# A change to a kernel

A Trainium2 kernel in raw Bass. Each change is traced through the code before it is run; then its result is given, and at the end why.

## The inputs

From the reference program:

~~~python
kernel_name = 'mk_adaln_d1_jaxref_r8_d2fa8e'
~~~

The reference program's inputs, by name, type and shape:

~~~text
L0_attn_x: float32 [2, 512, 256]
L0_attn_w_qkv: float32 [256, 768]
L0_attn_w_o: float32 [256, 256]
L0_attn_dw1: float32 [256, 1, 4, 128]
L0_attn_qkw: float32 [1, 4, 128, 4, 16]
L0_attn_dd_w: float32 [256, 1, 64]
L0_ffn_router_w: float32 [256, 8]
L0_ffn_gate_w: float32 [8, 256, 256]
L0_ffn_up_w: float32 [8, 256, 256]
L0_ffn_down_w: float32 [8, 256, 256]
L0_ffn_shared_gate_w: float32 [256, 256]
L0_ffn_shared_up_w: float32 [256, 256]
L0_ffn_shared_down_w: float32 [256, 256]
L0_c: float32 [2, 256]
L0_wmod: float32 [256, 1536]
~~~

## The kernel

This version passes the check below. Parts that the changes do not touch are left out, as marked.

~~~python
import concourse.bass as bass
from concourse import mybir
from contextlib import ExitStack, contextmanager
P = 128
F32 = mybir.dt.float32
BF16 = mybir.dt.bfloat16
ALU = mybir.AluOpType
ACT = mybir.ActivationFunctionType
AX = mybir.AxisListType
MASKED = 1e30
class Done:
    def __init__(self, sem):
        self.sem, self.base, self.n = sem, 0, 0
    def mark(self, ins, by=1):
        ins.then_inc(self.sem, by)
# ... lines 16 to 21 left out
        self.base, self.n = self.base + self.n + var * per, 0
        return saved
    def leave(self, saved, times, per):
        assert self.n == per, (self.n, per)
        self.base, self.n = saved[0], saved[1] + times * per
def adaln_layer(nc, x, w_qkv, w_oT, dw1, qkw, dd_w, router_w, gate_w, up_w, down_w,
                shared_gate, shared_up, shared_down, cT, wmod, slots_in, slots_out, out):
    BT, D = x.shape
# ... lines 30 to 32 left out
    TI = T // P
    KT = D // P
    C, _, M4 = qkw.shape
    N = M4 // 4
    HD = D // N
    R = 2
    G = N // 4
    E = router_w.shape[1]
    F = gate_w.shape[2]
    NSLOT = slots_in.shape[0] // P
    EW = KT * 2 * F + (F // P) * D
# ... lines 44 to 46 left out
    TRK = [P * (TI * s - s * (s - 1) // 2) for s in range(TI + 1)]
    assert D == 256 and N == 16 and C == 4 and TI == 4 and F == D and E == 8
    assert NSLOT * P >= BT + E * (P - 1) and NSLOT % 4 == 0
    with ExitStack() as ctx:
        def sb(name, shape, dt=F32):
            return ctx.enter_context(nc.sbuf_tensor(name, shape, dt))
        def sem(name):
            return ctx.enter_context(nc.semaphore(name))
        bank = [ctx.enter_context(nc.psum_tensor(f"bank{i}", [P, 512], F32)) for i in range(8)]
        xs = sb("xs", [P, NT, D])
        mod = sb("mod", [P, B, 6 * D])
        ident = sb("ident", [P, P])
        ident_b = sb("ident_b", [P, P], BF16)
        mask_b = sb("mask_b", [P, P], BF16)
        ones = sb("ones", [P, P])
        stats = sb("stats", [P, NT, 6])
        mean_var = sb("mean_var", [P, NT, 2])
        nw = sb("nw", [P, 3, 64])
        rstd = sb("rstd", [P, NT])
        rrms = sb("rrms", [P, 64])
        early = sb("early", [P, KT * 3 * D + KT * C * P])
        wqkv_s = early[:, 0:KT * 3 * D].rearrange("p (k n) -> p k n", k=KT)
        dw1_s = early[:, KT * 3 * D:].rearrange("p (k n) -> p k n", k=KT)
        qkw_s = sb("qkw_s", [P, C, M4])
        ddw_s = sb("ddw_s", [P, KT, 64])
        woT_s = sb("woT_s", [P, KT, D])
        c_s = sb("c_s", [P, KT * B])
# ... lines 74 to 79 stand in the diff
            n = shape[0] * shape[1]
            cut[0] += n
            return big[:, cut[0] - n:cut[0]].rearrange("p (a b) -> p a b", a=shape[0])
        V = part(NT, D)
        QK = part(NT, 2 * D)
        QT = part(KT, T)
        KTr = part(KT, T)
        QW = part(R * KT, T)
        KW = part(R * KT, T)
        assert cut[0] <= E * EW
        QC = sb("QC", [P, G, T])
        KC = sb("KC", [P, G, T])
        HQ = sb("HQ", [P, R, TRI[TI]])
        HK = sb("HK", [P, R, TRK[TI]])
        Hp = early[:, :].rearrange("p (r n) -> p r n", r=R)
        O = sb("O", [P, TI, D])
        VK = sb("VK", [P, TI, N, 2, HD])
        QCg = sb("QCg", [P, T])
        KCg = sb("KCg", [P, T])
        Wq2 = sb("Wq2", [P, TI, R, 4])
        Wk2 = sb("Wk2", [P, TI, R, 4])
        DG = sb("DG", [P, 2, TI, R, 2, P])
        late4 = sb("late4", [P, 4096])
        Hk = late4[:, 0:R * TRK[TI]].rearrange("p (r n) -> p r n", r=R)
# ... lines 104 to 106 left out
        XH = [Xf[:, 0:TRI[TI]], late4[:, R * TRK[TI]:R * TRK[TI] + TRI[TI]]]
        Y = sb("Y", [P, 2, T])
        YT = [Y[:, 1, 2 * P:3 * P], Y[:, 1, 0:2 * P], Xf[:, TRI[TI]:TRI[TI] + 3 * P], Y[:, 0, :]]
        hT = sb("hT", [P, 2, KT, P])
        ZT = [Y[:, 1, 3 * P:4 * P], late4[:, R * TRK[TI] + TRI[TI]:], Xf[:, TRI[TI] + 3 * P:TRI[TI] + 6 * P],
              hT[:, :, :, :].rearrange("p a k t -> p (a k t)")]
        PT = sb("PT", [P, 2, T])
        rowmin = sb("rowmin", [P, 4])
        rowsum = sb("rowsum", [P, 4])
        rsum = sb("rsum", [P, 4])
        w1r = sb("w1r", [P, TI, R])
        ou = sb("ou", [P, 2, D])
        c_rows = [Y[:, i // 2, D + P * (i % 2):D + P * (i % 2) + P] for i in range(KT * B)]
        RD = sb("RD", [P, 2 * TI, P])
        h = Y[:, :, 0:D]
        late = DG[:, 1, :, :, :, :].rearrange("p a b c d -> p (a b c d)")
        gl = late[:, 0:1024].rearrange("p (a n) -> p a n", a=2)
        gh = late[:, 1024:2048].rearrange("p (a c t) -> p a c t", a=2, c=C)
        wmod_s = [QC[:, :, :].rearrange("p a b -> p (a b)")[:, 0:6 * D],
                  KC[:, :, :].rearrange("p a b -> p (a b)")[:, 0:6 * D]]
# ... lines 127 to 132 stand in the diff
        back = stackv[:, NT * D:2 * NT * D].rearrange("p (t d) -> p t d", d=D)
        zeros = stackv[:, 3 * 1024:3 * 1024 + D]
        RING = 4
        slot_x = sq.rearrange("p (r d) -> p r d", r=RING)
        slot_y = PT[:, :, :].rearrange("p a (b d) -> p (a b) d", d=D)
        slot_xT = O[:, 0:2, :].rearrange("p s (k t) -> p s k t", k=KT)
        rl = sb("rl", [P, NT, E])
        rbest = sb("rbest", [P, NT])
        rone = sb("rone", [P, NT, E])
        rone_b = sb("rone_b", [P, NT, E], BF16)
        ones_b = sb("ones_b", [P, P], BF16)
        rank = sb("rank", [P, NT, E])
        eio = sb("eio", [P, E])
        rw_s = sb("rw_s", [P, KT, E])
        before = sb("before", [P, P], BF16)
        start_of = sb("start_of", [P, NT])
        below = sb("below", [P, E, E])
        slot_no = sb("slot_no", [P, NSLOT])
# ... lines 151 to 153 left out
        slot_expert = sb("slot_expert", [P, NSLOT], mybir.dt.int32)
        row_f = sb("row_f", [P, NT])
        row_of = sb("row_of", [P, NT], mybir.dt.uint32)
        d_x, d_c, d_wm, d_w, d_out = (sem(n) for n in ("d_x", "d_c", "d_wm", "d_w", "d_out"))
        d_zero, d_gu, d_shared, d_scatter = sem("d_zero"), sem("d_gu"), sem("d_shared"), sem("d_scatter")
        d_rows = [sem("d_rows0"), sem("d_rows1")]
        d_slot = [sem(f"d_slot{i}") for i in range(RING)]
        d_y = [sem(f"d_y{i}") for i in range(RING)]
        d_back = [sem(f"d_back{i}") for i in range(NT)]
        dve_done, pool_done = sem("dve_done"), sem("pool_done")
        dve_step, pe_step, pool_step = sem("dve_step"), sem("pe_step"), sem("pool_step")
        pool_ready, ones_ready = sem("pool_ready"), sem("ones_ready")
        c_exp, c_ready, mod_mm, mod_copied = (sem(n) for n in ("c_exp", "c_ready", "mod_mm", "mod_copied"))
        var_ready, root_ready = sem("var_ready"), sem("root_ready")
        h_ready, hT_mm, hT_ready = sem("h_ready"), sem("hT_mm"), sem("hT_ready")
        dwh_mm, g_sq, g_arg, g_tanh, g_ready = (sem(n) for n in ("dwh_mm", "g_sq", "g_arg", "g_tanh", "g_ready"))
        qkv_mm, proj_mm, proj_copied, qkv_copied = sem("qkv_mm"), sem("proj_mm"), sem("proj_copied"), sem("qkv_copied")
        stack_ready, stack_mm, stack_act, stack_dve = (sem(n) for n in ("stack_ready", "stack_mm", "stack_act", "stack_dve"))
# ... lines 172 to 179 stand in the diff
        hp_mm, hp_ready, hv_mm = sem("hp_mm"), sem("hp_ready"), sem("hv_mm")
        o_ready, oT_mm, oT_ready, ao_mm, x1_ready = (sem(n) for n in ("o_ready", "oT_mm", "oT_ready", "ao_mm", "x1_ready"))
        n2_ready, m2_ready = sem("n2_ready"), sem("m2_ready")
        h2_ready, h2_mm, h2_T, r_mm, r_max = (sem(n) for n in ("h2_ready", "h2_mm", "h2_T", "r_mm", "r_max"))
        half_ready, one_ready, rank_mm, rows_scaled, route_ready, slot_known = (
            sem(n) for n in ("half_ready", "one_ready", "rank_mm", "rows_scaled", "route_ready", "slot_known"))
        xT_mm, xT_ready, y_ready, zeros_ready = sem("xT_mm"), sem("xT_ready"), sem("y_ready"), sem("zeros_ready")
        gu_mm, th_ready, hm_ready, hmT_mm, hmT_ready, dn_mm, dn_read, out_ready = (
            sem(n) for n in ("gu_mm", "th_ready", "hm_ready", "hmT_mm", "hmT_ready", "dn_mm", "dn_read", "out_ready"))
        C_LOGIT, C_PT, C_HP, C_ONE, C_E, C_X1 = 16, 8, 8, 1, 2, 1
        STEPS = 4 * TI
# ... lines 191 to 198 stand in the diff
            return k % TI, k // TI % 4
        @contextmanager
        def counted(done, loop, times, per):
            with loop as var:
                saved = done.enter(var, per)
                yield var
                done.leave(saved, times, per)
        def run_groups(fori, step, lag):
            for k in range(lag):
                step(0, k, False)
            with fori(0, G - 1) as g:
                for k in range(lag, STEPS + lag):
                    step(g, k, False)
            for k in range(lag, STEPS + lag):
                step(G - 1, k, True)
        def run_tiles(fori, step, lag):
            for t in range(lag):
                step(0, t, False)
# ... lines 217 to 226 left out
        def weight(b, t, c, r, head):
            flat = W[:, :, :].rearrange("p t w -> p (t w)")
            return flat[:, bass.ds(b * (TI * C * M4) + head + (t * C * M4 + c * M4 + r * N), 1)]
        def weights_of(tile):
            return W[:, bass.ds(tile, 1), :].rearrange("p a (c i n) -> p (a c) i n", c=C, i=4)
        def expert_weights(base, e=None):
            if e is None:
                w = base
            else:
                w = base[:, bass.ds(e * EW, EW)]
            return (w[:, 0:2 * KT * F].rearrange("p (k n) -> p k n", k=KT),
                    w[:, 2 * KT * F:EW].rearrange("p (k n) -> p k n", k=F // P))
# ... lines 239 to 247 left out
        def there(j, last):
            return j >= -NT and (j < RING or not last)
        block = ctx.enter_context(nc.Block())
        @block.sync
        def _(sp):
# ... lines 253 to 272 left out
            def load_rows(b, g, p):
                sp.wait_ge(logit_read, (b * G + g) * STEPS + (8 * p + 8 - STEPS + C_LOGIT))
                for dst, src in ((QCg, QC), (KCg, KC)):
                    sp.dma_start(dst[64 * p:64 * p + 64, :], src[64 * p:64 * p + 64, bass.ds(g, 1), :].rearrange("q a t -> q (a t)")).then_inc(d_rows[p], 16)
            with sp.Fori(0, B - 1) as b:
                sp.wait_ge(stack_act, (b + 1) * 4 * TI)
                with sp.Fori(0, G) as g:
# ... lines 280 to 282 left out
            with sp.Fori(0, EARLY // 2) as g:
                for p in range(2):
                    load_rows(B - 1, g, p)
                    sp.wait_ge(hk_mm, B * 8)
                    sp.wait_ge(hk_copied, B * 8)
                    sp.wait_ge(vk_ready, NT)
                    e = g * 2 + p
                    load_expert(big[:, bass.ds(e * EW, EW)], *(w[bass.ds(e, 1)].rearrange("a k n -> (a k) n") for w in (gate_w, up_w, down_w)), d_gu)
            with sp.Fori(EARLY // 2, G) as g:
                for p in range(2):
                    load_rows(B - 1, g, p)
            sp.wait_ge(pv_mm, B * G * STEPS + C_E)
            for e in range(EARLY, E):
                load_expert(big[:, e * EW:(e + 1) * EW], gate_w[e], up_w[e], down_w[e], d_gu)
            load_expert(shared_s, shared_gate, shared_up, shared_down, d_shared)
            for r in range(RING):
                sp.sem_inc(d_y[r], 16)
# ... lines 300 to 308 left out
        def _(pool):
            pool.memset(ident[:, :], 0.0)
# ... lines 311 to 313 left out
            for m in (ident, ident_b):
                pool.affine_select(out=m[:, :], in_=m[:, :], compare_op=ALU.not_equal, fill=1.0,
                                   base=0, pattern=[[-1, P]], channel_multiplier=1)
            pool.affine_select(out=mask_b[:, :], in_=mask_b[:, :], compare_op=ALU.is_ge, fill=MASKED,
                               base=0, pattern=[[-1, P]], channel_multiplier=1)
            pool.memset(zeros, 0.0).then_inc(zeros_ready, 1)
            pool.memset(before[:, :], 1.0)
            pool.memset(ones_b[:, :], 1.0)
            pool.memset(below[:, :, :], 1.0).then_inc(pool_done, 1)
            pool.wait_ge(pool_done, 2)
            pool.affine_select(out=before[:, :], in_=before[:, :], compare_op=ALU.is_ge, fill=0.0,
                               base=-1, pattern=[[1, P]], channel_multiplier=-1)
            pool.affine_select(out=below[:, :, :], in_=below[:, :, :], compare_op=ALU.is_ge, fill=0.0,
                               base=-1, pattern=[[1, E], [-1, E]], channel_multiplier=0)
            pool.iota(start_of[:, :], pattern=[[P, NT]], base=0, channel_multiplier=0,
                      allow_small_or_imprecise_dtypes=True)
            pool.iota(slot_no[:, :], pattern=[[1, NSLOT]], base=0, channel_multiplier=0,
                      allow_small_or_imprecise_dtypes=True)
            pool.iota(eio[:, :], pattern=[[1, E]], base=0, channel_multiplier=0,
                      allow_small_or_imprecise_dtypes=True).then_inc(pool_ready, 1)
# ... lines 334 to 339 stand in the diff
                pool.wait_ge(x1_ready, b * TI + C_X1)
                for t in range(TI):
                    tile = b * TI + t
                    k3 = QK[:, tile, D:2 * D].rearrange("p (n h) -> p n h", n=N)
                    kc = stack[2].rearrange("p (n u h) -> p n u h", n=N, u=2)
                    if t > 0:
                        pool.wait_ge(stack_mm, tile * 5 - 4 + STACKS.index(2))
                    pool.sem_inc(pool_step, 1)
                    pool.tensor_copy(kc[:, :, 0, :], k3)
                    pool.tensor_tensor(kc[:, :, 1, :], k3, bc(DD[:, tile, N:2 * N], 2, HD), ALU.mult).then_inc(k_ready, 1)
                    if t > 0:
                        pool.wait_ge(stack_mm, tile * 5 - 4 + STACKS.index(4))
                    pool.sem_inc(pool_step, 1)
                    pool.tensor_copy(stack[4], QK[:, tile, :]).then_inc(k_ready, 1)
                pool.wait_ge(stack_act, (b + 1) * 4 * TI)
                pool.wait_ge(stack_dve, (b + 1) * TI)
                def copy_factors(g, p):
                    pool.wait_ge(logit_read, (b * G + g) * STEPS + (8 * p + 8 - STEPS + C_LOGIT))
                    pool.sem_inc(pool_step, 1)
                    for dst, c in ((Wq2, 0), (Wk2, 1)):
                        src = W[:, bass.ds(b * TI, TI), bass.ds(g * 4 + (c * M4 + 2 * N + 2 * p), N + 2)]
                        for r in range(R):
                            ins = pool.tensor_copy(dst[:, :, r, 2 * p:2 * p + 2], src[:, :, r * N:r * N + 2])
                    ins.then_inc(w2_ready, 1)
                def diagonals(g, p, s):
                    pool.wait_ge(w2_ready, (b * G + g) * 2 + (p + 1))
                    pool.tensor_tensor(DG[:, p, s, :, :, :], bc(bc(ident[:, :], 1, 2), 1, R),
# ... lines 367 to 373 stand in the diff
                        t, m = at(k)
                        y = YT[t][:, 0:P * (t + 1)]
# ... lines 376 to 387 stand in the diff
                        if i == 0:
                            pool.wait_ge(vk_ready, (b + 1) * TI)
                            pool.wait_ge(logit_read, (b + 1) * G * STEPS - 8 + C_LOGIT)
                        pool.tensor_tensor(VW[:, s, r, :].rearrange("p (n h) -> p n h", n=N), VK[:, s, :, 0, :],
                                           bc(weights_of(b * TI + s)[:, 3, 2 + r, :], 2, HD), ALU.mult).then_inc(vw_ready, 1)
                    def sum_diagonal(k):
# ... lines 394 to 401 stand in the diff
                        sum_diagonal(k - D_LAG)
                    if last and 8 + D_LAG <= k < 8 + D_LAG + TI * R:
                        value_factors(k - 8 - D_LAG)
                run_groups(pool.Fori, step, D_LAG)
            for t in range(NT):
                pool.wait_ge(m2_ready, t + 1)
                pool.tensor_tensor(rows[:, t, :], rows[:, t, :], mod[:, t // TI, 3 * D:4 * D], ALU.add).then_inc(h2_ready, 1)
            pool.wait_ge(route_ready, 1)
            for t in range(NT):
                pool.wait_ge(rows_scaled, t + 1)
                pool.indirect_dma_start(out=slots_in[:, :], out_offset=bass.IndirectOffsetOnAxis(ap=row_of[:, t:t + 1], axis=0),
                                        in_=rows[:, t, :], in_offset=None).then_inc(d_scatter, 16)
            pool.wait_ge(d_scatter, 16 * NT)
            for r in range(RING):
                pool.dma_start(slot_x[:, r, :], slots_in[P * r:P * (r + 1), :]).then_inc(d_slot[r], 16)
            with pool.Fori(0, NSLOT // RING - 1) as i:
                for r in range(RING):
                    pool.wait_ge(xT_mm, i * RING + (r + 1))
# ... lines 420 to 426 left out
        def _(act):
            act.sem_inc(pt_ready, C_E)
            act.sem_inc(hmT_ready, C_E)
            act.sem_inc(xT_ready, C_E)
            act.sem_inc(proj_copied, C_E)
            act.sem_inc(qkv_copied, C_E)
            act.wait_ge(d_c, 16)
            act.activation(c_e[:, 0, :], c_s[:, :], ACT.Exp, scale=-1.0).then_inc(c_exp, 1)
# ... lines 435 to 437 left out
            def modulation(j, b):
                act.wait_ge(mod_mm, j * B + b + 1)
                act.activation(mod[:, b, 512 * j:512 * j + 512], bank[(j * B + b) % 4][:, :], ACT.Copy).then_inc(mod_copied, 1)
# ... lines 441 to 443 left out
            def step(b, t, last):
                def h_transposed(t):
                    act.wait_ge(hT_mm, b * TI + t + 1)
                    act.activation(hT[:, t % 2, :, :], bank[4 * (t % 2)][:, 0:D].rearrange("p (k t) -> p k t", k=KT), ACT.Copy).then_inc(hT_ready, 1)
# ... lines 448 to 450 left out
                def tanh(t):
                    act.wait_ge(g_arg, b * TI + t + 1)
                    act.activation(gl[:, t % 2, :], gl[:, t % 2, :], ACT.Tanh, scale=0.7978845608028654).then_inc(g_tanh, 1)
                def qkv(t):
                    tile, bk = b * TI + t, bank[4 * (t % 2):4 * (t % 2) + 4]
                    act.wait_ge(qkv_mm, tile + 1)
                    act.activation(QK[:, tile, 0:D], bk[1][:, 0:D], ACT.Copy, scale=QSCALE)
                    act.activation(QK[:, tile, D:2 * D], bk[1][:, D:2 * D], ACT.Copy)
                    act.activation(V[:, tile, :], bk[0][:, D:2 * D], ACT.Copy).then_inc(qkv_copied, 1)
                def compositions(t):
                    tile, bk = b * TI + t, bank[4 * (t % 2) + 3]
                    act.wait_ge(proj_mm, tile + 1)
                    act.activation(DD[:, tile, :], bk[:, D:D + 64], ACT.Tanh)
                    act.activation(W[:, tile, :], bk[:, 0:D], ACT.Copy, scale=0.5).then_inc(proj_copied, 1)
                before_it = 1 <= t and (t - 1 < TI or not last)
                if before_it:
                    square(t - 1)
                if t < TI or not last:
# ... lines 469 to 480 left out
            with act.Fori(0, B) as b:
                def stacks_transposed(t):
                    tile, cols = b * TI + t, slice(P * t, P * (t + 1))
                    for i in STACKS:
                        if i != 3:
                            act.wait_ge(stack_mm, tile * 5 + STACKS.index(i) + 1)
                            bk = bank[i][:, :].rearrange("p (a t) -> p a t", t=P)
                            if i == 4:
                                act.activation(QT[:, :, cols], bk[:, 0:2, :], ACT.Copy)
                                ins = act.activation(KTr[:, :, cols], bk[:, 2:4, :], ACT.Copy)
                            else:
                                ins = act.activation({0: QC, 1: QW, 2: KC}[i][:, :, cols], bk, ACT.Copy)
                            ins.then_inc(stack_act, 1)
                def hq(t):
                    for r in range(R):
                        act.wait_ge(hq_mm, b * 8 + (2 * t + r + 1))
                        act.activation(HQ[:, r, TRI[t]:TRI[t + 1]], bank[5 + r][:, 0:P * (t + 1)], ACT.Copy).then_inc(hq_copied, 1)
                for t in range(TI + 1):
                    if t < TI:
                        stacks_transposed(t)
# ... lines 501 to 506 stand in the diff
                        t, m = at(k)
                        if k % 8 == 0:
                            act.wait_ge(w2_ready, (b * G + g) * 2 + (k // 8 + 1))
                        act.wait_ge(logit_read, base + (k - 3 + C_LOGIT))
# ... lines 511 to 516 stand in the diff
                        act.wait_ge(logit_read, base + (k + 1 + C_LOGIT))
                        act.activation(x, x, ACT.Exp, bias=rowmin[:, t:t + 1], scale=-1.0,
                                       accum_out=rowsum[:, t:t + 1]).then_inc(exp_done, 1)
                    def weights(k):
                        t, m = at(k)
                        head = g * 4 + (m + k // STEPS * 4)
                        w = W[:, :, :].rearrange("p t w -> p (t w)")[:, bass.ds(b * (TI * C * M4) + head + (t * C * M4 + 2 * M4), 2 * N)]
                        act.wait_ge(rsum_ready, base + (k + 1))
                        act.wait_ge(hp_added, base + (k - 3 + C_HP))
                        act.activation(w1r[:, t, :], w[:, 0:N + 1:N], ACT.Copy, scale=rsum[:, t:t + 1]).then_inc(w1r_ready, 1)
                    def transposed(k):
                        s, m = at(k)
                        act.wait_ge(pt_mm, base + (k + 1 + C_PT))
                        act.wait_ge(pv_mm, base + (k - 1 + C_E))
# ... lines 531 to 536 stand in the diff
                        weights(k - 1)
                    if k >= C_LAG:
                        transposed(k - C_LAG)
                    if k + 2 < STEPS or not last:
# ... lines 541 to 546 stand in the diff
                        t = i - 2
                        act.wait_ge(oT_mm, b * TI + t + 1)
                        act.activation(hT[:, t % 2, :, :], bank[6 + t % 2][:, D:2 * D].rearrange("p (k t) -> p k t", k=KT), ACT.Copy).then_inc(oT_ready, 1)
                    if i < TI:
                        if i >= 2:
                            act.wait_ge(hv_mm, b * TI + i - 1)
                        for r in range(R):
                            act.wait_ge(hp_mm, b * 8 + (2 * i + r + 1))
                            act.activation(X[:, i % 2 * 2 + r, 0:P * (i + 1)], bank[i % 2 * 2 + r][:, 0:P * (i + 1)], ACT.Copy).then_inc(hp_ready, 1)
            root(2, NT)
            for t in range(NT):
                act.wait_ge(h2_mm, t + 1)
                act.activation(x2T[:, :, P * t:P * (t + 1)], bank[t % 2][:, 0:D].rearrange("p (k t) -> p k t", k=KT), ACT.Copy).then_inc(h2_T, 1)
            act.wait_ge(r_max, 1)
            act.activation(rbest[:, :], rbest[:, :], ACT.Tanh, scale=0.5).then_inc(half_ready, 1)
            def step(i, j, last):
                def slot_transposed(j):
                    act.wait_ge(xT_mm, i * RING + (j + 1))
                    act.wait_ge(gu_mm, i * RING + (NT + j - 1))
                    act.activation(slot_xT[:, j % 2, :, :], bank[6 + j % 2][:, 0:D].rearrange("p (k t) -> p k t", k=KT), ACT.Copy).then_inc(xT_ready, 1)
                def tanh(j):
                    act.wait_ge(gu_mm, i * RING + (NT + j + 1))
                    act.wait_ge(hm_ready, i * RING + (NT + j - 1 + C_E))
                    act.activation(Y[:, j % 2, 0:F], bank[j % 2][:, 0:F], ACT.Tanh, scale=0.5).then_inc(th_ready, 1)
                def hidden_transposed(j):
                    act.wait_ge(hmT_mm, i * RING + (NT + j + 1 + C_E))
                    act.wait_ge(dn_mm, i * RING + (NT + j - 1 + C_E))
                    act.activation(hT[:, j % 2, :, :], bank[2 + j % 2][:, 0:F].rearrange("p (k t) -> p k t", k=KT), ACT.Copy).then_inc(hmT_ready, 1)
                if j >= 0 and there(j, last):
                    slot_transposed(j)
                if there(j - 2, last):
                    hidden_transposed(j - 2)
                if there(j - 1, last):
# ... lines 580 to 582 left out
        def _(dve):
# ... lines 584 to 586 left out
            dve.sem_inc(logit_read, C_LOGIT)
            dve.sem_inc(hp_added, C_HP)
            dve.sem_inc(hk_added, C_HP)
            dve.sem_inc(own_read, C_E)
            dve.sem_inc(x1_ready, C_X1)
            dve.sem_inc(hm_ready, C_E)
            dve.sem_inc(dn_read, C_E)
# ... lines 594 to 596 left out
            wait(done.mark(dve.tensor_scalar(c_e[:, 1, :], c_e[:, 0, :], 1.0, None, ALU.add)))
# ... lines 598 to 602 left out
            def variances(v):
# ... lines 604 to 607 left out
                dve.tensor_scalar(nw[:, 0, 0:NT], mean_var[:, :, 1], LN_EPS, None, ALU.add).then_inc(var_ready, 1)
            def rsqrt(i, n, r):
# ... lines 610 to 613 left out
                wait(done.mark(dve.tensor_scalar(nw[:, 2, 0:n], nw[:, 2, 0:n], -0.5, 1.5, ALU.mult, ALU.add)))
# ... lines 615 to 621 left out
            wait(done.mark(dve.tensor_scalar(mod[:, :, D:2 * D], mod[:, :, D:2 * D], 1.0, None, ALU.add)))
            def gates(b):
                part = lambda o: mod[:, bass.ds(b, 1), o * D:(o + 1) * D].rearrange("p b d -> p (b d)")
                wait(done.mark(dve.tensor_scalar(part(4), part(4), 1.0, None, ALU.add)))
                for i, o in enumerate((2, 5)):
# ... lines 627 to 632 left out
                    wait(done.mark(dve.tensor_tensor(gate, up, low, ALU.add)))
            def modulated(dst, tile, b, scale, shift):
                wait(done.mark(dve.tensor_scalar(dst, xs[:, tile, :], mean_var[:, tile, 0:1], rstd[:, bass.ds(tile, 1)], ALU.subtract, ALU.mult)))
                wait(done.mark(dve.tensor_tensor(dst, dst, mod[:, b, scale * D:(scale + 1) * D], ALU.mult)))
                return dve.tensor_tensor(dst, dst, mod[:, b, shift * D:(shift + 1) * D], ALU.add)
            def step(b, t, last):
                if t < TI or not last:
                    if t >= 2:
                        dve.wait_ge(hT_mm, b * TI + t - 1)
                        dve.sem_inc(dve_step, 1)
                    modulated(h[:, t % 2, :], b * TI + t, b + t // TI, 1, 0).then_inc(h_ready, 1)
                if t >= 1:
# ... lines 645 to 647 left out
                    wait(done.mark(dve.tensor_scalar(gl[:, p, :], gl[:, p, :], 0.044715, 1.0, ALU.mult, ALU.add)))
                    dve.tensor_tensor(gl[:, p, :], pre[:, :], gl[:, p, :], ALU.mult).then_inc(g_arg, 1)
                    dve.wait_ge(g_tanh, tile + 1)
                    dve.scalar_tensor_tensor(gh[:, p, :, :].rearrange("p c t -> p (c t)"), gl[:, p, :], 1.0, pre[:, :], ALU.add, ALU.mult).then_inc(g_ready, 1)
# ... lines 652 to 655 left out
            wait(done.mark(dve.tensor_reduce(nw[:, 0, :], sq.rearrange("p (a b) -> p a b", b=N), AX.X, ALU.add)))
            dve.tensor_scalar(nw[:, 0, :], nw[:, 0, :], 1.0 / N, RMS_EPS, ALU.mult, ALU.add).then_inc(var_ready, 1)
# ... lines 658 to 660 left out
            for o in (0, 2 * N):
                v = done.mark(dve.tensor_scalar(DD[:, :, o:o + N], DD[:, :, o:o + N], 1.0, None, ALU.add))
            wait(v)
            dve.wait_ge(pool_ready, 1)
            PER_B = 2 * G + TI * 3 + 11
            with dve.Fori(0, B) as b:
# ... lines 667 to 691 left out
                dve.sem_inc(dve_step, 1)
                dve.memset(Hk[:, :, :], 0.0)
                dve.memset(Hp[:, :, :], 0.0).then_inc(sums_clear, 1)
# ... lines 695 to 699 left out
                for s in range(TI):
                    for r in range(R):
                        n = 2 * s + r
                        dve.wait_ge(hk_mm, b * 8 + (n + 1))
                        dve.tensor_copy(HK[:, r, TRK[s]:TRK[s + 1]], bank[HK_BANKS[n]][:, 0:P * (TI - s)]).then_inc(hk_copied, 1)
                dve.wait_ge(sums_clear, b + 1)
                dve.sem_inc(dve_step, 1)
                def step(g, k, last):
                    base = (b * G + g) * STEPS
                    def logits(k):
                        t, m = at(k)
                        dve.wait_ge(logit_mm, base + (k + 1))
                        dve.wait_ge(term_ready, base + (k + 1))
                        dve.wait_ge(pt_mm, base + (k - 7 + C_PT))
                        dve.wait_ge(hp_added, base + (k - 7 + C_HP))
                        dve.sem_inc(dve_step, 1)
                        dve.tensor_tensor_reduce(out=XH[m % 2][:, TRI[t]:TRI[t + 1]], in0=bank[k % 4][:, 0:P * (t + 1)], in1=YT[t][:, 0:P * (t + 1)],
                                                 scale=1.0, scalar=3e38, op0=ALU.add, op1=ALU.min,
                                                 accum_out=rowmin[:, t:t + 1]).then_inc(logit_read, 1)
                    def sum_inverted(k):
                        t, m = at(k)
                        dve.wait_ge(exp_done, base + (k + 1))
                        dve.wait_ge(rd_ready, base + (k - 3 + C_HP))
                        dve.reciprocal(rsum[:, t:t + 1], rowsum[:, t:t + 1]).then_inc(rsum_ready, 1)
                    def query_sums(k):
                        t, m = at(k)
                        dve.wait_ge(w1r_ready, base + (k + 1))
                        dve.wait_ge(hp_added, base + (k - 3 + C_HP))
                        for r in range(R):
                            hp = Hp[:, r, TRI[t]:TRI[t + 1]]
                            ins = dve.scalar_tensor_tensor(hp, XH[m % 2][:, TRI[t]:TRI[t + 1]], w1r[:, t, r:r + 1], hp, ALU.mult, ALU.add)
                        ins.then_inc(hp_added, 1)
                    def key_sums(k):
                        s, m = at(k)
                        dve.wait_ge(pt_ready, base + (k + 1 + C_E))
                        dve.wait_ge(hk_added, base + (k - 3 + C_HP))
                        for r in range(R):
                            hk = Hk[:, r, TRK[s]:TRK[s + 1]]
                            ins = dve.scalar_tensor_tensor(hk, PT[:, k % 2, 0:P * (TI - s)], weight(b, s, 3, r, g * 4 + (m + k // STEPS * 4)), hk, ALU.mult, ALU.add)
                        ins.then_inc(hk_added, 1)
                    def own_outputs(p):
# ... lines 741 to 745 left out
                        dve.tensor_tensor(o, own[:, :, :, 1, :], o, ALU.add).then_inc(own_read, 1)
                    if k >= 1 and (k - 1 < STEPS or not last):
                        sum_inverted(k - 1)
                    if k < STEPS or not last:
                        logits(k)
                    if k >= V_LAG and (k - V_LAG < STEPS or not last):
                        key_sums(k - V_LAG)
                    if k >= 1 and (k - 1 < STEPS or not last):
# ... lines 754 to 760 left out
                def combine(t):
# ... lines 762 to 769 left out
                    dve.tensor_tensor(O[:, t, :], bank[6 + p][:, 0:D], O[:, t, :], ALU.add).then_inc(o_ready, 1)
                    dve.tensor_tensor(ou[:, 0, :], ou[:, 0, :], ou[:, 1, :], ALU.add).then_inc(o_ready, 1)
                    dve.wait_ge(o_ready, tile * 3 + 2)
                    dve.tensor_tensor(O[:, t, :], O[:, t, :], ou[:, 0, :], ALU.add).then_inc(o_ready, 1)
                    dve.wait_ge(o_ready, tile * 3 + 3)
                def residual(t):
# ... lines 776 to 778 left out
                    dve.tensor_tensor(xs[:, tile, :], xs[:, tile, :], ou[:, 0, :], ALU.add).then_inc(x1_ready, 1)
# ... lines 780 to 783 left out
                dve.wait_ge(own_read, (b + 1) * G * 2 + C_E)
# ... lines 785 to 804 left out
            wait(done.mark(dve.tensor_scalar(rl[:, :, :], bc(eio[:, :], 1, NT), -float(E), None, ALU.add)))
# ... lines 806 to 810 left out
            wait(done.mark(dve.tensor_scalar(rbest[:, :], rbest[:, :], 0.5, 0.5, ALU.mult, ALU.add)))
            for t in range(NT):
                dve.tensor_scalar(rows[:, t, :], rows[:, t, :], rbest[:, t:t + 1], None, ALU.mult).then_inc(rows_scaled, 1)
            def slots():
# ... lines 815 to 819 left out
                wait(done.mark(dve.tensor_reduce(tiles_of[:, 0, :], need, AX.X, ALU.add)))
                prior = ecmp[:, 0:E * E].rearrange("p (e f) -> p e f", f=E)
                wait(done.mark(dve.tensor_tensor(prior, bc(tiles_of[:, 0, :], 1, E), below[:, :, :], ALU.mult)))
                wait(done.mark(dve.tensor_reduce(tiles_of[:, 1, :], prior, AX.X, ALU.add)))
                v = done.mark(dve.tensor_tensor(tiles_of[:, 2, :], tiles_of[:, 0, :], tiles_of[:, 1, :], ALU.add))
                wait(done.mark(dve.scalar_tensor_tensor(rank[:, :, :], bc(tiles_of[:, 1, :], 1, NT), float(P),
                                                        bank[7][:, 0:NT * E].rearrange("p (t e) -> p t e", e=E), ALU.mult, ALU.add)))
                wait(done.mark(dve.tensor_tensor(rank[:, :, :], rank[:, :, :], rone[:, :, :], ALU.mult)))
                wait(done.mark(dve.tensor_reduce(row_f[:, :], rank[:, :, :], AX.X, ALU.add)))
# ... lines 829 to 831 left out
                wait(done.mark(dve.tensor_reduce(slot_e[:, :], ended, AX.X, ALU.add)))
                dve.tensor_scalar(slot_expert[:, :], slot_e[:, :], float(E - 1), None, ALU.min).then_inc(slot_known, 1)
            def step(i, j, last):
                def hidden(j):
                    p = j % 2
                    dve.wait_ge(th_ready, i * RING + (NT + j + 1))
                    wait(done.mark(dve.scalar_tensor_tensor(Y[:, p, 0:F], Y[:, p, 0:F], 1.0, bank[p][:, 0:F], ALU.add, ALU.mult)))
                    dve.wait_ge(hmT_mm, i * RING + (NT + j - 1 + C_E))
                    dve.scalar_tensor_tensor(X[:, p, 0:F], bank[p][:, F:2 * F], 0.5, Y[:, p, 0:F], ALU.mult, ALU.mult).then_inc(hm_ready, 1)
                def output(j):
                    y = bank[4 + j % 2][:, 0:D]
                    dve.wait_ge(dn_mm, i * RING + (NT + j + 1 + C_E))
                    if j < 0:
# ... lines 845 to 847 left out
                        v = done.mark(dve.tensor_tensor(xs[:, t, :], xs[:, t, :], ou[:, t % 2, :], ALU.add))
                        wait(v)
                    else:
# ... lines 851 to 854 left out
                        dve.sem_inc(y_ready, 1)
                if there(j - 1, last):
# ... lines 857 to 859 left out
                if there(j - 3, last):
# ... lines 861 to 864 left out
            for t in range(NT):
# ... lines 866 to 869 left out
                dve.tensor_tensor(xs[:, t, :], xs[:, t, :], ou[:, t % 2, :], ALU.add).then_inc(out_ready, 1)
        @block.tensor
        def _(pe):
            pe.sem_inc(pt_mm, C_PT)
            pe.sem_inc(pv_mm, C_E)
            pe.sem_inc(hmT_mm, C_E)
            pe.sem_inc(dn_mm, C_E)
# ... lines 877 to 887 left out
            def step(b, t, last):
                def h_transposes(t):
# ... lines 890 to 892 left out
                    for k in range(KT):
                        mm = pe.transpose(bank[4 * p][:, k * P:(k + 1) * P], h[:, p, k * P:(k + 1) * P], ident[:, :])
# ... lines 895 to 902 left out
                def qkv(t):
                    p = t % 2
                    bk = bank[4 * p:4 * p + 4]
                    pe.wait_ge(proj_copied, b * TI + (t - 1 + C_E))
                    for k in range(KT):
                        pe.matmul(bk[1][:, :], hT[:, p, k, :], wqkv_s[:, k, 0:2 * D], start=(k == 0), stop=(k == KT - 1))
                    for k in range(KT):
                        pe.matmul(bk[0][:, D:2 * D], hT[:, p, k, :], wqkv_s[:, k, 2 * D:3 * D], start=(k == 0), stop=(k == KT - 1))
                    for k in range(KT):
                        mm = pe.matmul(bk[3][:, D:D + 64], hT[:, p, k, :], ddw_s[:, k, :], start=(k == 0), stop=(k == KT - 1))
# ... lines 913 to 919 left out
                before_it = 1 <= t and (t - 1 < TI or not last)
# ... lines 921 to 924 left out
                if t < TI or not last:
# ... lines 926 to 934 left out
            with pe.Fori(0, B) as b:
                def stack_transposes(t):
                    tile = b * TI + t
                    for o, i in enumerate(STACKS):
# ... lines 939 to 947 left out
                        for a in range(4):
                            mm = pe.transpose(bank[i][:, a * P:(a + 1) * P], stack[i][:, a * P:(a + 1) * P], ident[:, :])
# ... lines 950 to 958 left out
                def hk(s):
                    for r in range(R):
                        n = 2 * s + r
                        if n >= 6:
                            pe.wait_ge(hk_copied, b * 8 + (n - 5))
                        for k in range(KT):
                            mm = pe.matmul(bank[HK_BANKS[n]][:, 0:P * (TI - s)], KW[:, r * KT + k, P * s:P * (s + 1)], QT[:, k, P * s:T], start=(k == 0), stop=(k == KT - 1))
                        mm.then_inc(hk_mm, 1)
                for t in range(TI + 1):
                    if t < TI:
                        stack_transposes(t)
                    if t >= 1:
                        hq(t - 1)
                pe.wait_ge(stack_dve, (b + 1) * TI)
                for s in range(TI):
                    hk(s)
                pe.wait_ge(hq_copied, (b + 1) * 8)
                pe.wait_ge(hk_copied, (b + 1) * 8)
                pe.sem_inc(pe_step, 1)
                def step(g, k, last):
                    base = (b * G + g) * STEPS
                    def logits(k):
                        t, m = at(k)
                        row, p, j = 32 * m, m // 2, m % 2
# ... lines 983 to 996 stand in the diff
                        pe.matmul(bk[:, t * P:(t + 1) * P], ident_b[:, :], mask_b[:, :], start=False, stop=True).then_inc(logit_mm, 1)
                    def transposes(k):
                        s, m = at(k)
                        pe.wait_ge(rd_ready, base + (k - s + TI + C_HP))
                        pe.wait_ge(pt_ready, base + (k - 1 + C_E))
                        for t in range(s, TI):
                            mm = pe.matmul(bank[4 + k % 2][:, (t - s) * P:(t - s + 1) * P], XH[m % 2][:, TRI[t] + s * P:TRI[t] + (s + 1) * P],
                                           RD[:, m % 2 * TI + t, :], start=True, stop=True)
                        mm.then_inc(pt_mm, 1)
                    def values(k):
                        s, m = at(k)
                        pe.wait_ge(pt_ready, base + (k + 1 + C_E))
                        head = g * 4 + (m + k // STEPS * 4)
                        p, j = m // 2, m % 2
                        if s == 0 and j == 0:
                            pe.wait_ge(own_read, (b * G + g) * 2 + (k // 8 - 1 + C_E))
                            pe.sem_inc(pe_step, 1)
                        for t in range(s, TI):
                            mm = pe.matmul(bank[6 + p][:, (t * 2 + j) * 2 * HD:(t * 2 + j + 1) * 2 * HD], PT[:, k % 2, (t - s) * P:(t - s + 1) * P],
                                           VK[:, s, bass.ds(head, 1), :, :].rearrange("p a u h -> p (a u h)"),
                                           start=(s == 0 and t == 0 and j == 0), stop=(s == t), skip_group_check=True)
                        mm.then_inc(pv_mm, 1)
                    if k < STEPS or not last:
                        logits(k)
                    if k >= T_LAG and (k - T_LAG < STEPS or not last):
# ... lines 1022 to 1025 left out
                pe.wait_ge(hp_added, (b + 1) * G * STEPS + C_HP)
                pe.wait_ge(hk_added, (b + 1) * G * STEPS + C_HP)
                pe.wait_ge(vw_ready, (b + 1) * (TI * R))
                pe.wait_ge(own_read, (b + 1) * G * 2 + C_E)
                def sums_transposes(t):
                    if t >= 2:
                        pe.wait_ge(hp_ready, b * 8 + 2 * t - 2)
                    for r in range(R):
                        for s in range(t + 1):
                            mm = pe.transpose(bank[t % 2 * 2 + r][:, s * P:(s + 1) * P], Hp[:, r, TRI[t] + s * P:TRI[t] + (s + 1) * P], ident[:, :])
                        mm.then_inc(hp_mm, 1)
                def sums_values(t):
# ... lines 1038 to 1045 left out
                    for r in range(R):
                        for s in range(t + 1):
                            off = TRK[s] + P * (t - s)
                            mm = pe.matmul(bank[6 + p][:, 0:D], Hk[:, r, off:off + P], VW[:, s, r, :], start=(r == 0 and s == 0), stop=(r == R - 1 and s == t))
                    mm.then_inc(hv_mm, 1)
                def output_transposes(t):
                    pe.wait_ge(o_ready, (b * TI + t + 1) * 3)
                    for k in range(KT):
                        mm = pe.transpose(bank[6 + t % 2][:, D + k * P:D + (k + 1) * P], O[:, t, k * P:(k + 1) * P], ident[:, :])
# ... lines 1055 to 1074 left out
            for t in range(NT):
# ... lines 1076 to 1078 left out
                for k in range(KT):
                    mm = pe.transpose(bank[t % 2][:, k * P:(k + 1) * P], rows[:, t, k * P:(k + 1) * P], ident[:, :])
# ... lines 1081 to 1093 left out
            def step(i, j, last):
                def slot_transposes(j):
# ... lines 1096 to 1101 left out
                    for k in range(KT):
                        mm = pe.transpose(bank[6 + j % 2][:, k * P:(k + 1) * P], slot_x[:, r, k * P:(k + 1) * P], ident[:, :])
# ... lines 1104 to 1106 left out
                def gate_up(j):
# ... lines 1108 to 1111 left out
                    else:
                        pe.wait_ge(xT_ready, i * RING + (j + 1 + C_E))
                        src, (w, _) = slot_xT[:, j % 2, :, :], expert_weights(big, expert_of(j))
# ... lines 1115 to 1118 left out
                def hidden_transposes(j):
                    pe.wait_ge(hm_ready, i * RING + (NT + j + 1 + C_E))
                    pe.wait_ge(hmT_ready, i * RING + (NT + j - 1 + C_E))
                    for c in range(KT):
                        mm = pe.transpose(bank[2 + j % 2][:, c * P:(c + 1) * P], X[:, j % 2, c * P:(c + 1) * P], ident[:, :])
                    mm.then_inc(hmT_mm, 1)
                def down(j):
                    _, w = expert_weights(shared_s) if j < 0 else expert_weights(big, expert_of(j))
# ... lines 1127 to 1131 left out
                if j >= 0 and there(j, last):
                    slot_transposes(j)
                if there(j - 1, last):
# ... lines 1135 to 1137 left out
                if there(j - 2, last):
                    hidden_transposes(j - 2)
                if there(j - 3, last):
# ... lines 1141 to 1181 left out
~~~

## The check

Each version is built for the chip and then run in the instruction-level simulator with its race detector on. The run must end, and the outputs must be finite and agree with the reference within bounds. A version can fail by a data race, a semaphore race, a deadlock, NaN or inf, wrong values, a read of memory that it has not written, or a refusal by the build. The simulator fills memory that was never written with NaN and refuses most reads of bytes that still belong to an earlier tile. The race detector takes semaphore waits and drains, with what follows from them, as order. Queue order serves between TensorE's matmuls and transposes, except in the row-tile case below; on another engine it does not order a compute instruction's write after an earlier compute instruction's read, whatever the distance. It also counts as data races, when nothing orders them, two engines on one PSUM bank and 32-partition quadrant, reads included; two matmuls from different row tiles of one tiling mode into one bank and quadrant; and two Pool instructions in which different Q7 cores both read or both write the same 16 partitions, the cores being counted from each operand's start partition. A wait on an engine's compute instruction covers its earlier compute instructions. Most reads of SBUF or PSUM bytes last written under another tensor's name are refused, padding included.

## Change 1, to the kernel above

~~~diff
--- before.py
+++ after.py
@@ -74,6 +74,9 @@
         c_e = sb("c_e", [P, 3, KT * B])
         W = sb("W", [P, NT, C * M4])
         DD = sb("DD", [P, NT, 64])
+        EARLY = 6
+        assert EARLY % 2 == 0 and EARLY // 2 <= G
+        SUMMED = 2
         big = sb("big", [P, E * EW])
         cut = [0]
         def part(*shape):
@@ -127,6 +130,9 @@
         stackv = late4
         stack = [stackv[:, 512 * i:512 * i + 512] for i in range(5)]
         sq = DG[:, 0, :, :, :, :].rearrange("p a b c d -> p (a b c d)")[:, 0:1024]
+        widths = [P * (TI - s) for s in range(SUMMED)]
+        KZ = [[big[:, EARLY * EW + TRK[s] + u * TRK[SUMMED]:EARLY * EW + TRK[s] + u * TRK[SUMMED] + widths[s]] for s in range(SUMMED)]
+              for u in range(3)]
         shared_s = QC[:, :, :].rearrange("p a b -> p (a b)")[:, 0:EW]
         x2T = late.rearrange("p (k t) -> p k t", k=KT)
         rows = stackv[:, 0:NT * D].rearrange("p (t d) -> p t d", d=D)
@@ -172,8 +178,8 @@
         hq_mm, hk_mm, hq_copied, hk_copied = sem("hq_mm"), sem("hk_mm"), sem("hq_copied"), sem("hk_copied")
         k_ready, vk_ready = sem("k_ready"), sem("vk_ready")
         w2_ready, pair_ready, vw_ready = sem("w2_ready"), sem("pair_ready"), sem("vw_ready")
-        own_read, sums_clear, term_ready, rsum_ready, w1r_ready, rd_ready, hk_added = (
-            sem(n) for n in ("own_read", "sums_clear", "term_ready", "rsum_ready", "w1r_ready", "rd_ready", "hk_added"))
+        own_read, sums_clear, term_ready, rsum_ready, w1r_ready, rd_ready, hk_added, kz_prod, kz_ready = (
+            sem(n) for n in ("own_read", "sums_clear", "term_ready", "rsum_ready", "w1r_ready", "rd_ready", "hk_added", "kz_prod", "kz_ready"))
         logit_mm, logit_read, prod_ready = sem("logit_mm"), sem("logit_read"), sem("prod_ready")
         exp_done, hp_added = sem("exp_done"), sem("hp_added")
         pt_mm, pt_ready, pv_mm = sem("pt_mm"), sem("pt_ready"), sem("pv_mm")
@@ -191,8 +197,7 @@
         T_LAG, C_LAG, V_LAG = 6, 7, 8
         STACKS = (0, 2, 1, 4, 3)
         HK_BANKS = (7, 0, 1, 2, 3, 4, 7, 0)
-        EARLY = 6
-        assert EARLY % 2 == 0 and EARLY // 2 <= G
+        Z_LAG = 2
         D_LAG = 2
         P_LAG = 2
         def at(k):
@@ -334,6 +339,7 @@
             pool.wait_ge(pool_ready, 1)
             pool.sem_inc(pair_ready, C_ONE)
             pool.sem_inc(rd_ready, C_HP)
+            pool.sem_inc(kz_ready, SUMMED)
             pool.wait_ge(d_zero, 16)
             pool.wait_ge(proj_copied, NT + C_E)
             with pool.Fori(0, B) as b:
@@ -367,7 +373,7 @@
                                        bc(Wk2[:, s, :, 2 * p:2 * p + 2], 3, P), ALU.mult).then_inc(pair_ready, 1)
                 pool.wait_ge(k_ready, (b + 1) * 2 * TI)
                 copy_factors(0, 0)
-                for s in range(TI):
+                for s in range(SUMMED, TI):
                     diagonals(0, 0, s)
                 def step(g, k, last):
                     def term(k):
@@ -376,12 +382,17 @@
                         pool.wait_ge(prod_ready, (b * G + g) * STEPS + (k + 1))
                         pool.sem_inc(pool_step, 1)
                         pool.tensor_tensor(y, y, ZT[t][:, 0:P * (t + 1)], ALU.add).then_inc(term_ready, 1)
+                    def key_sum(head, s):
+                        z = KZ[head % 2][s]
+                        pool.wait_ge(kz_prod, (b * G + g) * 4 * SUMMED + (head * SUMMED + s + 1))
+                        pool.sem_inc(pool_step, 1)
+                        pool.tensor_tensor(z, z, KZ[2][s], ALU.add).then_inc(kz_ready, 1)
                     def prepare(k):
                         gk, p = (g + k // STEPS, 1) if k % STEPS < 8 else (g + 1, 0)
                         if p == 1 or not last:
                             if k % 8 == 0:
                                 copy_factors(gk, p)
-                            if k % 2 == 1:
+                            if k % 2 == 1 and k % 8 // 2 >= SUMMED:
                                 diagonals(gk, p, k % 8 // 2)
                     def value_factors(i):
                         s, r = i // R, i % R
@@ -394,8 +405,13 @@
                         t, m = at(k)
                         pool.wait_ge(rsum_ready, (b * G + g) * STEPS + (k + 1))
                         pool.tensor_tensor(RD[:, m % 2 * TI + t, :], ident[:, :], rsum[:, t:t + 1].broadcast_to([P, P]), ALU.mult).then_inc(rd_ready, 1)
+                    if k == 0:
+                        for s in range(SUMMED):
+                            key_sum(0, s)
                     if k < STEPS or not last:
                         term(k)
+                    if k >= Z_LAG and (k - Z_LAG) % TI < SUMMED and ((k - Z_LAG) // TI + 1 < 4 or not last):
+                        key_sum((k - Z_LAG) // TI + 1, (k - Z_LAG) % TI)
                     if k >= P_LAG and (k - P_LAG < STEPS or not last):
                         prepare(k - P_LAG)
                     if k >= D_LAG and (k - D_LAG < STEPS or not last):
@@ -501,6 +517,7 @@
                     if t >= 1:
                         hq(t - 1)
                 act.wait_ge(hq_copied, (b + 1) * 8)
+                act.wait_ge(hk_copied, (b + 1) * 8)
                 def step(g, k, last):
                     base = (b * G + g) * STEPS
                     def product(k):
@@ -511,6 +528,14 @@
                         act.activation(YT[t][:, 0:P * (t + 1)], HQ[:, 0, TRI[t]:TRI[t + 1]], ACT.Copy, scale=Wq2[:, t, 0, m:m + 1])
                         act.activation(ZT[t][:, 0:P * (t + 1)], HQ[:, 1, TRI[t]:TRI[t + 1]], ACT.Copy,
                                        scale=Wq2[:, t, 1, m:m + 1]).then_inc(prod_ready, 1)
+                    def key_product(head, s):
+                        m = head % 4
+                        n = (b * G + g) * 4 * SUMMED + (head * SUMMED + s)
+                        act.wait_ge(w2_ready, (b * G + g) * 2 + (head // 2 + 1))
+                        act.wait_ge(logit_read, base + (TI * (head - 1) + C_LOGIT))
+                        act.wait_ge(kz_ready, n + 1)
+                        act.activation(KZ[m % 2][s], HK[:, 0, TRK[s]:TRK[s + 1]], ACT.Copy, scale=Wk2[:, s, 0, m:m + 1])
+                        act.activation(KZ[2][s], HK[:, 1, TRK[s]:TRK[s + 1]], ACT.Copy, scale=Wk2[:, s, 1, m:m + 1]).then_inc(kz_prod, 1)
                     def exponential(k):
                         t, m = at(k)
                         x = XH[m % 2][:, TRI[t]:TRI[t + 1]]
@@ -531,6 +556,8 @@
                         act.wait_ge(hk_added, base + (k - 1 + C_HP))
                         act.activation(PT[:, k % 2, 0:P * (TI - s)], bank[4 + k % 2][:, 0:P * (TI - s)], ACT.Copy).then_inc(pt_ready, 1)
                     if k == 0:
+                        for s in range(SUMMED):
+                            key_product(0, s)
                         product(0)
                         product(1)
                     if k >= 1 and (k - 1 < STEPS or not last):
@@ -541,6 +568,8 @@
                         product(k + 2)
                     if k < STEPS or not last:
                         exponential(k)
+                    if k % TI < SUMMED and k // TI <= 4 and (k // TI + 1 < 4 or not last):
+                        key_product(k // TI + 1, k % TI)
                 run_groups(act.Fori, step, C_LAG)
                 for i in range(TI + 2):
                     if i >= 2:
@@ -983,14 +1012,18 @@
                         bk = bank[k % 4]
                         if k % 8 == 0:
                             pe.wait_ge(d_rows[p], (b * G + g) * 32 + (k // STEPS + 1) * 32)
-                        if k % 8 < TI:
-                            pe.wait_ge(pair_ready, (b * G + g) * (2 * TI) + (k // 8 * TI + (t + 1) + C_ONE))
+                        if k % 8 < TI and t >= SUMMED:
+                            pe.wait_ge(pair_ready, (b * G + g) * (2 * (TI - SUMMED)) + (k // 8 * (TI - SUMMED) + (t + 1 - SUMMED) + C_ONE))
+                        if t < SUMMED:
+                            pe.wait_ge(kz_ready, (b * G + g) * 4 * SUMMED + (k // TI * SUMMED + (t + 1 + SUMMED)))
                         pe.wait_ge(logit_read, base + (k - 3 + C_LOGIT))
                         pe.sem_inc(pe_step, 1)
                         pe.matmul(bk[:, 0:P * (t + 1)], QCg[row:row + 32, P * t:P * (t + 1)],
                                   KCg[row:row + 32, 0:P * (t + 1)],
                                   start=True, stop=False, tile_position=(row, 0))
-                        for s in range(t + 1):
+                        for s in range(min(SUMMED, t + 1)):
+                            pe.matmul(bk[:, s * P:(s + 1) * P], KZ[m % 2][s][:, P * (t - s):P * (t - s + 1)], ident[:, :], start=False, stop=False)
+                        for s in range(SUMMED, t + 1):
                             for r in range(R):
                                 off = TRK[s] + P * (t - s)
                                 pe.matmul(bk[:, s * P:(s + 1) * P], HK[:, r, off:off + P], DG[:, p, s, r, j, :], start=False, stop=False)
~~~

### Trace

1. Hunks in order.
   - EARLY moves up and SUMMED = 2 is added.
   - `widths` and `KZ` carve three sets of two strips from `big` at EARLY * EW.
   - Semaphores `kz_prod` and `kz_ready` are new.
   - Z_LAG = 2 is new.
   - Pool adds 2 to `kz_ready` at the start.
   - The first `diagonals` calls cover only s = 2, 3.
   - Pool gains `key_sum`, `prepare` skips s < 2, and `key_sum` is called at k == 0 and at a lag of 2.
   - ACT waits for `hk_copied`.
   - ACT gains `key_product`, called for head 0 at k == 0 and for head k//TI + 1 at the end of each step under `k // TI <= 4`.
   - PE changes its `pair_ready` count, waits on `kz_ready`, and uses KZ against `ident` for s < 2.

2. Space of KZ. With D = F = 256 and KT = 2, EW = 1024 + 512 = 1536, so EARLY * EW = 9216. `c_rows` indexes Y[:, i // 2] for KT * B rows in two planes, which fits B = 2 and NT = 8. The parts of `big` are then V 0..2048, QK ..6144, QT ..7168, KTr ..8192, QW ..10240 and KW ..12288. TRK = 0, 512, 896, so the strips span 9216 to 9216 + 3*896 = 11904. That is inside `big`, over the tail of QW and most of KW.

3. Are QW and KW dead when ACT first writes KZ? ACT waits `hq_copied` at (b+1)*8, which follows every `hq_mm`, and now `act.wait_ge(hk_copied, (b + 1) * 8)`, which follows every `hk_mm`. Both sets of matmul reads are therefore finished. The same wait orders ACT's new reads of HK behind DVE's copies. The tensor name stays `big`. On the next b, ACT rewrites QW behind `stack_mm`, and PE reaches that only after its KZ matmuls. The experts loaded early end at 9216, and experts 6 and 7 wait for the last `pv_mm`. This part is ordered.

4. Reuse of the strips. Let n = global head * 2 + s. Pool's start value of 2 makes `kz_ready` equal n + 3 after sum n. ACT waits n + 1, which is sum n - 2: the previous head with the same s. That frees KZ[2][s]. KZ[m % 2][s] was read by head h - 2, whose last logit step is 4(h-1) - 1. `logit_read` at base + 4*(head - 1) + C_LOGIT is exactly the DVE read after that matmul. No overwrite race appears here.

5. PE counts. For t < 2 the wait is 8g + 2*(k//4) + t + 3, which is sum n for s = t, and steps with t = 2, 3 come after the same head's t = 1. `pair_ready` now grows by 4 per group: at k%8 = 2 the formula gives 1 + C_ONE and at 3 it gives 2 + C_ONE, matching diagonals 2 and 3. At k = 10, 11 it gives 3 and 4 plus C_ONE. These agree. The KZ product and sum apply the same per-partition factors as the removed r pair of DG products.

6. Factors. `key_product` reads Wk2 columns m. `copy_factors` for p = 0 of the next group waits until eight logit steps of the present group are read, after heads 0 and 1 have been consumed. For p = 1 it waits for all sixteen of the previous group. The `w2_ready` wait at 2g + head//2 + 1 matches the copies: head 2 needs 2, and head 4 needs 3. No factor is overwritten early.

7. Pool calls by hand. `run_groups(pool.Fori, step, D_LAG)` runs k = 0, 1 and then k = 2..17 per group. k = 0 gives head 0. The body gives k = 2, 3 head 1; 6, 7 head 2; 10, 11 head 3; 14, 15 head 4, which is the next group's head 0. That is eight sums per group, contiguous.

8. ACT calls by hand. `run_groups(act.Fori, step, C_LAG)` has C_LAG = 7, so its prologue is k = 0..6 and each body runs `range(lag, STEPS + lag)`, k = 7..22.
   - Prologue: head 0 at k = 0, head 1 at k = 0, 1, head 2 at k = 4, 5. That makes six products.
   - Body with g = 0: k = 8, 9 head 3; k = 12, 13 head 4; k = 16, 17 head 5.
   - At k = 20, 21, k % TI is 0 and 1, but k // TI is 5, and `k // TI <= 4` rejects it.

   Could head 6 (head 2 of group 1) be issued elsewhere? The next body starts at k = 7, and its first match is k = 8, head 3 with g = 1, i.e. head 7. The `if k == 0` block is only in the prologue. Nothing else calls `key_product`, so head 6 is never produced.

9. Follow the counter. Before the second body, ACT has made 6 + 6 = 12 increments of `kz_prod`. Pool in g = 1, k = 6 runs key_sum(2, 0), which waits for 1*8 + 2*2 + 0 + 1 = 13. ACT's next product is key_product(3, 0) with g = 1: n = 8 + 6 = 14. It first waits for `kz_ready` at 15, which needs sum 12, the very sum Pool is waiting to start. `kz_prod` stays at 12 and `kz_ready` stays at 2 + 12 = 14. Pool waits on ACT and ACT waits on Pool. PE for k = 8 of group 1 needs 8 + 4 + 0 + 3 = 15 and stops as well, and DVE stops behind it.

10. Does anything stop it sooner? Group 0 needs only heads 0..3. Head 1's product at k = 0 needs `kz_ready` 3, given by Pool's key_sum(0, 0), itself fed by the first product. Head 4 at k = 12 needs `w2_ready` 3 from Pool's k = 10, which needs eight logit reads, already past. Group 0 runs. The new operands are SBUF fp32 on Pool, ACT and PE, all readable there. PE output stays in bank k % 4, as for the other products.

11. Weighing. KZ over QW and KW looked the riskiest in memory, and the `hq_copied` and `hk_copied` waits close it. The certain fault is the bound `k // TI <= 4`, which drops one head in every non-last body and leaves ACT, Pool and PE waiting for ever in the first batch, second group. It holds on every schedule. The forecast is a deadlock.

Verdict before the run: it deadlocks (chance of passing: 3 in 100).

### Result

The version deadlocked.

~~~text
DeadlockException: Deadlock detected!
simulate(): machine quiescent with 7 timeline(s) still parked — deadlock:
  Core 0: ACT waits for DVE, DVE waits for PL, PL waits for ACT.
  The program has branches, so an instruction said to be still to come may never run.
  Core 0: ACT is stuck at I-1714 (Activation, kernel.py:543): logit_read (Sem175) is 39 and must be >= 40. DVE I-7418 (ISA, kernel.py:745) adds 1 on each pass of its loop, and DVE is stuck in that loop at I-3799; 31 more instructions would add to it.
  Core 0: DVE is stuck at I-3799 (EventSemaphore, just before kernel.py:745): term_ready (Sem167) is 23 and must be >= 24. PL I-552 (TensorTensor, kernel.py:384) adds 1 on each pass of its loop, and PL is stuck in that loop at I-659; 31 more instructions would add to it.
  Core 0: PL is stuck at I-659 (EventSemaphore, just before kernel.py:389): kz_prod (Sem172) is 12 and must be >= 13. ACT I-1491 (Activation, kernel.py:538) adds 1 on each pass of its loop, and ACT is stuck in that loop at I-1714; 13 more instructions would add to it.
  Core 0: PE is stuck at I-7330 (FusedRegOps, just before kernel.py:1021): kz_ready (Sem173) is 14 and must be >= 15. PL I-542 (TensorTensor, kernel.py:389) adds 1 on each pass of its loop, and PL is stuck in that loop at I-659; 15 more instructions would add to it.
  Core 0: SP is stuck at I-7062 (FusedRegOps, just before kernel.py:281): logit_read (Sem175) is 39 and must be >= 40. DVE I-7418 (ISA, kernel.py:745) adds 1 on each pass of its loop, and DVE is stuck in that loop at I-3799; 31 more instructions would add to it.
~~~

## Trying a fix

Steps 8 and 9 found this: `k // TI <= 4` drops head 6. `kz_prod` stays at 12 against Pool's 13 and `kz_ready` at 14 against PE's 15. ACT, however, parks earlier, in `exponential(7)` of the second group, with `logit_read` 39 against 40. The bound must go.

~~~diff
--- before.py
+++ after.py
@@ -569,5 +569,5 @@
                     if k < STEPS or not last:
                         exponential(k)
-                    if k % TI < SUMMED and k // TI <= 4 and (k // TI + 1 < 4 or not last):
+                    if k % TI < SUMMED and (k // TI + 1 < 4 or not last):
                         key_product(k // TI + 1, k % TI)
                 run_groups(act.Fori, step, C_LAG)
~~~

Prologue and bodies now issue heads 0 to 2, then 3 to 6 per body, and the last body issues only head 3, so each product occurs once and in order. Head 6 at k = 20 needs `w2_ready` at 2g + 4 and the sums of head 5, both given by Pool's next k = 2 and 3. Strip reuse stays ordered by `logit_read` and `kz_ready`. The remaining risk is a race or a wrong value that the deadlock hid. Chance of passing: 88 in 100.

The patched version passed the check.

The pass confirms the dropped head was the fault, and that no race or wrong value lay hidden behind it in the simulator; the patched version was not run on a chip. The patch cures: ACT now makes the missing products, and each looped body makes eight, as Pool's does. It adds no wait and gives up no part of the change. Pool's `key_sum` call has no such bound, so it needs no mending.

## Why change 1 failed

The deciding rule comes from the code's own counts: a counted wait is met only once the producer's increments reach its count. Pool's waits count eight products in each looped body, and ACT made six there. Before the change no such call existed. ACT's neighbouring call of `product(k + 2)` is guarded by `k + 2 < STEPS or not last`, which drops nothing in a looped body, and Pool prepared the factors of s < 2 itself. A chip would hang too: the Trainium skill's page on debugging hangs lists unsatisfiable semaphore waits as a cause. This was not run on a chip.

The trace in hindsight. Step 8 decided it: the dropped k = 20 and 21. Step 9 has the right Pool wait and PE wait, but misplaces two engines.

Step 9, "It first waits for `kz_ready` at 15": ACT never reaches `key_product(3, 0)` of that group. It parks in `exponential(7)`, and even `key_product` waits on `w2_ready` and `logit_read` before `kz_ready`.

Step 9, "DVE stops behind it": DVE stops on `term_ready`, owed by Pool, not behind PE.

The failing run confirms step 10's claim that group 0 runs. The patched version settles the simulator's view of the strips over QW and KW and of the other counts.

To carry over. When a producer is software-pipelined across loop trips, list the indices that each engine issues over its own shifted range of k, and check that the increments made before each wait reach its count on every trip, including those of indices past the group's end.
